# A change to a kernel

A Trainium2 kernel in raw Bass. Each change is traced through the code before it is run; then its result is given, and at the end why.

## The inputs

From the reference program:

~~~python
kernel_name = 'mk_conv_attn_hybrid_d2_conv_nchw128_622d8a'
~~~

The reference program's inputs, by name, type and shape:

~~~text
x: float32 [32, 128, 28, 28]
L0_conv_w_shift1: float32 [128, 128, 3, 3]
L0_conv_w_add1: float32 [128, 128, 3, 3]
L0_conv_bn1_gamma: float32 [128]
L0_conv_bn1_beta: float32 [128]
L0_conv_w_shift2: float32 [128, 128, 3, 3]
L0_conv_w_add2: float32 [128, 128, 3, 3]
L0_conv_bn2_gamma: float32 [128]
L0_conv_bn2_beta: float32 [128]
L1_attn_W: float32 [384, 128]
L1_attn_b: float32 [384]
L1_ffn_router_w: float32 [128, 8]
L1_ffn_router_b: float32 [8]
L1_ffn_expert_w: float32 [8, 128, 128]
L1_ffn_expert_b: float32 [8, 128]
~~~

## The kernel

This version passes the check below. Parts that the changes do not touch are left out, as marked.

~~~python
import numpy as np
import concourse.bass as bass
from concourse import mybir
from contextlib import ExitStack
F32 = mybir.dt.float32
U32 = mybir.dt.uint32
ALU = mybir.AluOpType
ACT = mybir.ActivationFunctionType
AX = mybir.AxisListType
C = 128
H = W = 28
HP, WP = H + 2, W + 2
# ... lines 13 to 23 left out
PER_GROUP = C // GROUPS
JS = 2
STEPS = PER_GROUP // JS
ACT_TAPS = 4
ACT_SLOTS, DVE_SLOTS = 5, 6
TILES = (
# ... lines 30 to 37 left out
def plan():
# ... lines 39 to 41 left out
    first, last = [len(TILES[0])] * JS, [0] * JS
    for q in range(len(TILES[0])):
        quad = []
        for g in range(GROUPS):
# ... lines 46 to 56 left out
            first[p], last[p] = min(first[p], q), max(last[p], q)
# ... lines 58 to 62 left out
    return quads, act, dve, first, last
# ... lines 64 to 75 left out
    before = []
# ... lines 77 to 86 left out
def adder_layer(nc, name, chunks, load_chunk, norm, w_shift, w_add, store, stats_out):
    ctx = ExitStack()
    with ctx:
        def sb(n, shape, dt=F32):
            return ctx.enter_context(nc.sbuf_tensor(f"{name}_{n}", shape, dt))
        def sem(n):
            return ctx.enter_context(nc.semaphore(f"{name}_{n}"))
# ... lines 94 to 112 left out
        psum = ctx.enter_context(nc.psum_tensor(f"{name}_psum", [C, 8, 512], F32))
        dist = psum[:, 0:BANKS, 0:BANK_PIX]
        piece_ps = psum[:, BANKS, 0:PIECE_PIX]
# ... lines 116 to 149 left out
        def over_chunks(eng, body):
            if chunks > 2:
                with eng.Fori(0, chunks // 2 - 1) as i:
# ... lines 153 to 156 left out
        def over_steps(eng, first, last, step):
            with eng.Fori(first, last) as jj:
# ... lines 159 to 161 left out
        def _(sp):
            sp.dma_start(wraw, w_shift).then_inc(weights_in, 16)
            sp.dma_start(wadd[:].rearrange("p g j t -> p (g j t)"), w_add).then_inc(weights_in, 16)
            sp.sem_inc(stored, 16 * store.dmas)
# ... lines 166 to 169 left out
            def chunk_io(c, parity, last_pair):
# ... lines 171 to 174 left out
                sp.sem_inc(passed, 1)
# ... lines 176 to 180 left out
        def _(pool):
# ... lines 182 to 192 left out
            def normalise(c):
                if norm is None:
                    return
                scale, shift = norm
                x = inner(xin)
                pool.wait_ge(input_in, 16 * LOADS * (c + 1))
                pool.sem_inc(passed, 1)
                pool.tensor_scalar(x, x, scale, shift, ALU.mult, ALU.add).then_inc(normed, 1)
                pool.wait_ge(normed, c * NORM_STEPS + 1)
                pool.sem_inc(passed, 1)
                pool.tensor_scalar(x, x, 0.0, None, ALU.max).then_inc(normed, 1)
            def stage(c, jj):
                for p in range(JS):
                    pool.wait_ge(quads_done, (c * STEPS + jj) * QUADS + LAST_QUAD[p] + 1)
                    pool.sem_inc(passed, 1)
# ... lines 208 to 213 left out
            def chunk_help(c, parity, more):
# ... lines 215 to 221 left out
                src = window(y[parity], ACT_TAPS)
                for n in range(BOX_STEPS):
                    if n:
                        pool.wait_ge(boxed, c * BOX_STEPS + n)
                        src = rows_of(box[:, :])
                    pool.tensor_tensor(rows_of(box[:, :]), src, window(y[parity], ACT_TAPS + 1 + n), ALU.add)\
# ... lines 228 to 231 left out
        def _(dve):
            dve.sem_inc(dve_kept, N_DVE_BANKS)
            dve.sem_inc(counted, BANKS)
# ... lines 235 to 242 left out
            link(dve.scalar_tensor_tensor(wbit, wpow, float(np.sqrt(np.float32(2))), wmag, ALU.mult, ALU.is_lt))
            link(dve.scalar_tensor_tensor(wpow, wbit, 1.0, wpow, ALU.add, ALU.mult))
            link(dve.scalar_tensor_tensor(wpow, wmag, THRESHOLD, wpow, ALU.is_ge, ALU.mult))
# ... lines 246 to 248 left out
            link(dve.tensor_tensor(wflat, wraw, wpow, ALU.add))
            link(dve.tensor_reduce(wsum_taps[:, :], wadd[:, :, :, ACT_TAPS:TAPS].rearrange("p g j t -> p (g j) t"),
                                   axis=AX.X, op=ALU.add))
            dve.wait_ge(wsum_done, 1)
            link(dve.tensor_copy(wsum[:, :], psum[:, BANKS, 0:1]))
# ... lines 254 to 258 left out
            def body(c, parity, more, jj):
                u = c * STEPS + jj
                sums = 0
                for t, (q, p, g, taps) in enumerate(DVE_PLAN):
# ... lines 263 to 268 left out
                    for tap in taps[1:]:
# ... lines 270 to 272 left out
                        ins = dve.scalar_tensor_tensor(tile, window(y[parity], tap), w_now[:, p, g, tap:tap + 1], tile,
                                                       ALU.max, ALU.add)
# ... lines 275 to 279 left out
            def chunk_work(c, parity, more):
                dve.wait_ge(piece_kept, BANKS + c * STEPS)
                dve.sem_inc(passed, 1)
                over_steps(dve, 0, STEPS, lambda jj: body(c, parity, more, jj))
                for b in range(1, BANKS, 2):
                    dve.wait_ge(sums_done, c * BANKS + b + 1)
                    dve.tensor_scalar(box[:, b * BANK_PIX:(b + 1) * BANK_PIX], dist[:, b, :], wsum[:, 0:1], None, ALU.add)\
# ... lines 287 to 296 left out
        def _(act):
            def body(c, parity, jj):
                u = c * STEPS + jj
                for t, (q, p, g, (tap,)) in enumerate(ACT_PLAN):
# ... lines 301 to 303 left out
                    act.activation(rows_of(act_ring[:, ACT_SLOT[t], :]), window(y[parity], tap), ACT.Abs,
                                   bias=w_now[:, p, g, tap:tap + 1], scale=-1.0).then_inc(act_tiles, 1)
            def chunk_work(c, parity, more):
                act.wait_ge(piece_kept, BANKS + c * STEPS)
                act.sem_inc(passed, 1)
                over_steps(act, 0, STEPS, lambda jj: body(c, parity, jj))
                for b in range(0, BANKS, 2):
                    act.wait_ge(sums_done, c * BANKS + b + 1)
                    act.activation(box[:, b * BANK_PIX:(b + 1) * BANK_PIX], dist[:, b, :], ACT.Identity,
                                   bias=wsum[:, 0:1], scale=1.0).then_inc(act_kept, 1)
            act.sem_inc(act_kept, N_ACT_BANKS)
# ... lines 315 to 318 left out
        def _(pe):
            pe.sem_inc(quads_done, QUADS)
            pe.wait_ge(cleared, 8)
            pe.wait_ge(wstep, 10)
            pe.matmul(psum[:, BANKS, 0:1], wsum_taps[:, :], ones[:, 0:1], start=True, stop=True).then_inc(wsum_done, 1)
            pe.wait_ge(wstep, 11)
            def piece(ps, row0, rows):
                for tap in range(TAPS):
                    last = pe.matmul(rows_of(ps), wq[:, tap, :], window(xin, tap, row0, rows),
                                     start=(tap == 0), stop=(tap == TAPS - 1))
                last.then_inc(piece_done, 1)
            def input_ready(c):
                if norm is None:
# ... lines 332 to 337 left out
            def body(c, parity, more, jj):
                u = c * STEPS + jj
                for q, quad in enumerate(QUAD_PLAN):
# ... lines 341 to 349 left out
                    for b in range(BANKS):
                        for g, (t, is_act, p) in enumerate(quad):
                            tile = act_ring[:, ACT_SLOT[t], :] if is_act else dve_ring[:, DVE_SLOT[t], :]
                            last = pe.matmul(dist[PER_GROUP * g:PER_GROUP * (g + 1), b, :],
# ... lines 354 to 356 left out
                    last.then_inc(quads_done, 1)
# ... lines 358 to 370 left out
                              stop=True, skip_group_check=True).then_inc(sums_done, 1)
            over_chunks(pe, chunk_work)
TOK = H * W
TT = 112
NT = TOK // TT
# ... lines 376 to 381 stand in the diff
DEN_EPS = 1e-6
def batch_norm_scale(nc, name, stats, gamma, beta, scale, shift):
    with (
        nc.sbuf_tensor(f"{name}_mv", [C, 2], F32) as mv,
        nc.sbuf_tensor(f"{name}_gb", [C, 2], F32) as gb,
        nc.sbuf_tensor(f"{name}_half", [C, 1], F32) as half,
        nc.sbuf_tensor(f"{name}_rstd", [C, 1], F32) as rstd,
        nc.semaphore(f"{name}_params_in") as params_in,
        nc.semaphore(f"{name}_mv_ready") as mv_ready,
        nc.semaphore(f"{name}_half_ready") as half_ready,
        nc.semaphore(f"{name}_rstd_ready") as rstd_ready,
        nc.semaphore(f"{name}_scaled") as scaled,
        nc.Block() as block,
    ):
# ... lines 396 to 400 left out
        def _(pool):
            pool.memset(half[:], -0.5).then_inc(half_ready, 1)
            pool.wait_ge(half_ready, 1)
            pool.wait_ge(mv_ready, 2)
            pool.tensor_tensor(rstd[:], mv[:, 1:2], half[:], ALU.pow).then_inc(rstd_ready, 1)
        @block.vector
        def _(dve):
            dve.bn_aggr(mv[:], stats[:].rearrange("p n s -> p (n s)")).then_inc(mv_ready, 1)
            dve.wait_ge(mv_ready, 1)
            dve.tensor_scalar(mv[:, 1:2], mv[:, 1:2], BN_EPS, None, ALU.add).then_inc(mv_ready, 1)
            dve.wait_ge(rstd_ready, 1)
            dve.wait_ge(params_in, 32)
            dve.tensor_tensor(scale, gb[:, 0:1], rstd[:], ALU.mult).then_inc(scaled, 1)
            dve.wait_ge(scaled, 1)
            dve.tensor_tensor(shift, mv[:, 0:1], scale, ALU.mult).then_inc(scaled, 1)
            dve.wait_ge(scaled, 2)
            dve.tensor_tensor(shift, gb[:, 1:2], shift, ALU.subtract).then_inc(scaled, 1)
def token_layer(nc, images, conv_image, x_image, scale, shift, wqkv, b_qkv, b_v, router_w, router_b,
                expert_w, expert_b, out_image):
    ctx = ExitStack()
    with ctx:
        def sb(n, shape, dt=F32):
            return ctx.enter_context(nc.sbuf_tensor(f"t_{n}", shape, dt))
        def sem(n):
            return ctx.enter_context(nc.semaphore(f"t_{n}"))
        ident = sb("ident", [C, C])
        causal = sb("causal", [TT, TT])
        minus_half = sb("minus_half", [TT, NT])
        rank = sb("rank", [TT, E])
# ... lines 430 to 435 stand in the diff
        w_expert = sb("w_expert", [C, E * C])
        bias_expert = sb("bias_expert", [NT * E, NT * C])
        conv_in = sb("conv_in", [C, TOK])
        x_in = sb("x_in", [C, TOK])
        pre = sb("pre", [C, TOK])
# ... lines 441 to 447 left out
        norm_a_ch = sb("norm_a_ch", [C, TOK])
        low = [sb(f"low_{s}", [C, TOK]) for s in "qk"]
# ... lines 450 to 452 left out
        v_tok = sb("v_tok", [TT, NT, V1])
# ... lines 454 to 457 left out
        t2 = sb("t2", [TT, NT, C])
# ... lines 459 to 463 left out
        norm_b_ch = sb("norm_b_ch", [C, TOK])
        prob = sb("prob", [TT, NT, E])
        work = sb("work", [TT, NT, E])
        mask1 = sb("mask1", [TT, NT, E])
        mask2 = sb("mask2", [TT, NT, E])
# ... lines 469 to 474 stand in the diff
        def by_channels(bank):
            return [(slice(0, SPLIT), psum[:, bank, 0:SPLIT]), (slice(SPLIT, TOK), psum[:, bank + 1, 0:TOK - SPLIT])]
        def ch_tile(bank, t):
            return psum[:, bank + t // PER_BANK, (t % PER_BANK) * TT:(t % PER_BANK + 1) * TT]
        def by_tokens(bank):
            return psum[0:TT, bank:bank + 2, :].rearrange("p b (t c) -> p (b t) c", c=C)[:, 0:NT, :]
        def tok_tile(bank, t):
            return psum[0:TT, bank + t // PER_BANK, (t % PER_BANK) * C:(t % PER_BANK + 1) * C]
        def score_tile(t):
            return psum[0:TT, t // PER_BANK, (t % PER_BANK) * TT:(t % PER_BANK + 1) * TT]
        def state_tile(t):
            return psum[:, 2 + t // O_BANK, (t % O_BANK) * V1:(t % O_BANK + 1) * V1]
        def o_tile(t):
            return psum[0:TT, t // O_BANK, (t % O_BANK) * V1:(t % O_BANK + 1) * V1]
        def cols(t):
            return slice(t * TT, (t + 1) * TT)
        T01, B23, EXPERTS, B67 = 0, 2, 4, 6
        logits_ps = psum[0:TT, B67, 0:NT * E].rearrange("p (t e) -> p t e", e=E)
        gate_ps = psum[0:NT * E, B67 + 1, 0:TT]
        consts_in = sem("consts_in")
        const_made = sem("const_made")
        const_sum = sem("const_sum")
        loaded = sem("loaded")
        pre_ready = sem("pre_ready")
# ... lines 499 to 507 left out
        qk_ps = sem("qk_ps")
        low_ready = sem("low_ready")
        exp_ready = sem("exp_ready")
        qk_ready = sem("qk_ready")
        v_ps = sem("v_ps")
        v_ready = sem("v_ready")
# ... lines 514 to 524 left out
        rstd_b_ready = sem("rstd_b_ready")
        norm_b_ready = sem("norm_b_ready")
        norm_b_ps = sem("norm_b_ps")
        norm_b_ch_ready = sem("norm_b_ch_ready")
        logits_made = sem("logits_made")
        gate_step = sem("gate_step")
# ... lines 531 to 550 stand in the diff
            def load(n):
                sp.dma_start(conv_in[:, :], conv_image(n)).then_inc(loaded, 16)
                sp.dma_start(x_in[:, :], x_image(n)).then_inc(loaded, 16)
            def keep(n):
                sp.wait_ge(out_ch_ready, n + 2)
                sp.dma_start(out_image(n), out_ch[:, :]).then_inc(out_stored, 16)
            sp.sem_inc(out_stored, 16)
            load(0)
            sp.dma_start(w_qkv[:].rearrange("p s c -> p (s c)"), wqkv).then_inc(consts_in, 16)
            sp.dma_start(bias_qk[:, :], b_qkv).then_inc(consts_in, 16)
            sp.dma_start(bias_v[:, :], b_v).then_inc(consts_in, 16)
            sp.dma_start(w_router[:, :], router_w).then_inc(consts_in, 16)
            sp.dma_start(bias_router[:, :], router_b).then_inc(consts_in, 16)
            sp.dma_start(w_expert[:, :], expert_w).then_inc(consts_in, 16)
            sp.wait_ge(const_made, 8)
            for t in range(NT):
# ... lines 567 to 577 stand in the diff
        CONSTS = 16 * (6 + NT)
        @block.gpsimd
        def _(pool):
            pool.memset(ident[:], 0.0).then_inc(const_made, 1)
            pool.memset(causal[:], 1.0).then_inc(const_made, 1)
            pool.memset(minus_half[:], -0.5).then_inc(const_made, 1)
            pool.memset(bias_expert[:], 0.0).then_inc(const_made, 1)
            pool.memset(v_tok[:, :, C:V1], 1.0).then_inc(const_made, 1)
            pool.memset(rank[:], 1.0).then_inc(const_made, 1)
            pool.wait_ge(const_made, 6)
            pool.affine_select(out=ident[:], in_=ident[:], compare_op=ALU.not_equal, fill=1.0, base=0,
# ... lines 589 to 591 left out
            for e in range(E - 1):
                pool.memset(rank[:, e:e + 1], float(E - e)).then_inc(const_made, 1)
            def rstd(n, stat, mv, var, var_made, out, ready):
                pool.wait_ge(stat, 2 * NT * (n + 1))
                pool.sem_inc(passed, 1)
                pool.tensor_scalar(var[:], mv[:, :, 1], LN_EPS, None, ALU.add).then_inc(var_made, 1)
                pool.wait_ge(var_made, n + 1)
                pool.tensor_tensor(out[:], var[:], minus_half[:], ALU.pow).then_inc(ready, 1)
            def rstd_of_a(n):
# ... lines 601 to 610 stand in the diff
                dve.wait_ge(loaded, 32 * (n + 1))
                dve.scalar_tensor_tensor(pre[:, :], conv_in[:, :], scale, x_in[:, :], ALU.mult, ALU.add)\
                    .then_inc(pre_ready, 1)
            def stats(n, src, st, mv, stat):
                for t in range(NT):
                    dve.bn_stats(st[:, t, :], src[:, t, :]).then_inc(stat, 1)
                for t in range(NT):
                    if t == 0:
                        dve.wait_ge(stat, 2 * NT * n + NT)
                        dve.sem_inc(passed, 1)
                    dve.bn_aggr(mv[:, t, :], st[:, t, :]).then_inc(stat, 1)
            def normalise(src, mv, rstd, out, ready):
                for t in range(NT):
                    last = dve.tensor_scalar(out[:, t, :], src[:, t, :], mv[:, t, 0:1], rstd[:, t:t + 1],
                                             ALU.subtract, ALU.mult)
                last.then_inc(ready, 1)
            def a_stats(n):
                dve.wait_ge(t_tok_ready, n + 1)
                stats(n, t_tok, st_a, mv_a, stat_a)
# ... lines 630 to 641 stand in the diff
                    for at, ps in by_channels(bank):
                        last = dve.scalar_tensor_tensor(qk[s][:, at], ps, bias_qk1[:, s:s + 1], low[s][:, at],
                                                        ALU.add, ALU.max)
# ... lines 645 to 651 stand in the diff
                dve.wait_ge(score_ps, n + 1)
                mask = causal[:, :].rearrange("p (o c) -> p o c", o=1)
                for t, k in ((0, PER_BANK), (PER_BANK, NT - PER_BANK)):
                    last = dve.tensor_tensor(score[:, t:t + k, :],
                                             psum[0:TT, t // PER_BANK, 0:k * TT].rearrange("p (t c) -> p t c", c=TT),
                                             mask.broadcast_to((TT, k, TT)), ALU.mult)
                last.then_inc(score_ready, 1)
            def a_state(n):
                dve.wait_ge(state_ps, n + 1)
                dve.tensor_copy(state[:, 1, :], state_tile(0)).then_inc(state_step, 1)
                for t in range(2, NT):
                    dve.wait_ge(state_step, (NT - 1) * n + t - 1)
                    dve.tensor_tensor(state[:, t, :], state_tile(t - 1), state[:, t - 1, :], ALU.add)\
                        .then_inc(state_step, 1)
            def a_out(n):
                dve.wait_ge(o_ps, n + 1)
                full = psum[0:TT, 0:2, 0:O_BANK * V1].rearrange("p b (t c) -> p b t c", c=V1)[:, :, :, C:V1]
                dve.tensor_scalar(den[:, 0:6].rearrange("p (b t o) -> p b t o", b=2, o=1), full, DEN_EPS, None, ALU.add)\
                    .then_inc(den_step, 1)
                dve.tensor_scalar(den[:, 6:7], o_tile(6)[:, C:V1], DEN_EPS, None, ALU.add).then_inc(den_step, 1)
                dve.wait_ge(den_step, 3 * n + 2)
                dve.reciprocal(rden[:, :], den[:, 0:NT]).then_inc(den_step, 1)
                dve.wait_ge(den_step, 3 * n + 3)
                for t in range(NT):
                    last = dve.scalar_tensor_tensor(t2[:, t, :], o_tile(t)[:, 0:C], rden[:, t:t + 1], t_tok[:, t, :],
                                                    ALU.mult, ALU.add)
                last.then_inc(t2_ready, 1)
            def b_stats(n):
                dve.wait_ge(t2_ready, n + 1)
                stats(n, t2, st_b, mv_b, stat_b)
            def b_norm(n):
                dve.wait_ge(rstd_b_ready, n + 1)
                normalise(t2, mv_b, rstd_b, norm_b, norm_b_ready)
            def b_router(n):
                at = [0]
                def step(ins):
                    at[0] += 1
                    ins.then_inc(gate_step, 1)
                    dve.wait_ge(gate_step, GATE_STEPS * n + at[0])
                def per_expert(x):
                    return x.rearrange("p (t o) -> p t o", o=1).broadcast_to((TT, NT, E))
                ranks = rank[:, :].rearrange("p (o e) -> p o e", o=1).broadcast_to((TT, NT, E))
                biases = bias_router[:, :].rearrange("p (o e) -> p o e", o=1).broadcast_to((TT, NT, E))
                some, first, second, total = (top[:, i, :] for i in range(4))
                def highest(out, x):
                    step(dve.tensor_reduce(out, x[:, :, :], axis=AX.X, op=ALU.max))
                dve.wait_ge(logits_made, n + 1)
                step(dve.tensor_tensor(prob[:, :, :], logits_ps, biases, ALU.add))
                highest(some, prob)
                step(dve.tensor_tensor(prob[:, :, :], prob[:, :, :], per_expert(some), ALU.subtract))
                dve.wait_ge(prob_exp, n + 1)
                step(dve.tensor_reduce(total, prob[:, :, :], axis=AX.X, op=ALU.add))
                step(dve.reciprocal(total, total))
                step(dve.tensor_tensor(prob[:, :, :], prob[:, :, :], per_expert(total), ALU.mult))
                for value, mask in ((first, mask1), (second, mask2)):
                    highest(value, prob)
                    step(dve.tensor_tensor(work[:, :, :], prob[:, :, :], per_expert(value), ALU.is_equal))
                    step(dve.tensor_tensor(work[:, :, :], work[:, :, :], ranks, ALU.mult))
                    highest(some, work)
                    step(dve.tensor_tensor(mask[:, :, :], work[:, :, :], per_expert(some), ALU.is_equal))
                    if mask is mask1:
                        step(dve.scalar_tensor_tensor(prob[:, :, :], mask[:, :, :], -2.0, prob[:, :, :], ALU.mult, ALU.add))
                step(dve.tensor_tensor(total, first, second, ALU.add))
                step(dve.reciprocal(total, total))
                step(dve.tensor_tensor(first, first, total, ALU.mult))
                step(dve.tensor_tensor(second, second, total, ALU.mult))
                step(dve.tensor_tensor(gate[:, :, :], mask1[:, :, :], per_expert(first), ALU.mult))
                step(dve.tensor_tensor(work[:, :, :], mask2[:, :, :], per_expert(second), ALU.mult))
# ... lines 720 to 777 stand in the diff
                act.wait_ge(pre_ready, n + 1)
                act.activation(t_ch[:, :], pre[:, :], ACT.Relu, bias=shift, scale=1.0).then_inc(t_ch_ready, 1)
            def a_t_tok(n):
                act.wait_ge(t_ps, n + 1)
                act.copy(t_tok[:, :, :], by_tokens(T01)).then_inc(t_tok_ready, 1)
            def keep_channels(out, bank, made, at_least, ready):
                act.wait_ge(made, at_least)
                for at, ps in by_channels(bank):
                    last = act.copy(out[:, at], ps)
                last.then_inc(ready, 1)
# ... lines 788 to 796 stand in the diff
            def b_norm(n):
                keep_channels(norm_b_ch, B67, norm_b_ps, n + 1, norm_b_ch_ready)
            def b_prob(n):
                act.wait_ge(gate_step, GATE_STEPS * n + 3)
                act.activation(prob[:, :, :], prob[:, :, :], ACT.Exp).then_inc(prob_exp, 1)
# ... lines 802 to 834 stand in the diff
                pe.wait_ge(ready, at_least)
                for t in range(NT):
                    last = pe.transpose(ch_tile(bank, t), src[:, t, :], ident[0:TT, 0:TT])
                last.then_inc(made, 1)
            def to_tokens(src, bank, made):
                for t in range(NT):
                    last = pe.transpose(tok_tile(bank, t), src[:, cols(t)], ident[:, :])
                last.then_inc(made, 1)
            def a_t(n):
                pe.wait_ge(t_ch_ready, n + 1)
                if not isinstance(n, int) or n > 0:
                    pe.wait_ge(t2_ready, n)
                to_tokens(t_ch, T01, t_ps)
            def a_norm(n):
                to_channels(norm_a, B23, norm_a_ready, n + 1, norm_a_ps)
            def a_qk(n):
                pe.wait_ge(norm_a_ch_ready, n + 1)
                for s, bank in ((0, T01), (1, B23)):
                    for at, ps in by_channels(bank):
# ... lines 854 to 871 stand in the diff
            def a_out(n):
                pe.wait_ge(score_ready, n + 1)
                pe.wait_ge(state_step, (NT - 1) * (n + 1))
                for t in range(NT):
                    last = pe.matmul(o_tile(t), score[:, t, :], v_tok[:, t, :], start=True, stop=(t == 0))
                    if t:
                        last = pe.matmul(o_tile(t), q_ch[:, cols(t)], state[:, t, :], start=False, stop=True)
                last.then_inc(o_ps, 1)
            def b_norm(n):
                pe.wait_ge(out_ch_ready, n + 1)
                to_channels(norm_b, B67, norm_b_ready, n + 1, norm_b_ps)
            def b_router(n):
                pe.wait_ge(norm_b_ch_ready, n + 1)
                for t in range(NT):
                    last = pe.matmul(logits_ps[:, t, :], norm_b_ch[:, cols(t)], w_router[:, :], start=True, stop=True)
                last.then_inc(logits_made, 1)
            def b_gates(n):
# ... lines 889 to 940 stand in the diff
        self.x = x
    def __call__(self, sp, xin, chunk, done):
        view = xin[:].rearrange("p (h n) w -> p h n w", n=IMGS)
        for n in range(IMGS):
            sp.dma_start(view[:, 1:1 + H, n, 1:1 + W],
# ... lines 946 to 968 left out
def build(nc, x, w_shift1, w_add1, gamma1, beta1, w_shift2, w_add2, gamma2, beta2, wqkv, b_qkv, b_v, router_w,
          router_b, expert_w, expert_b, out):
    images = x.shape[0]
    chunks = images // IMGS
    kept1 = nc.dram_tensor("kept1", (chunks, C, PIX), F32).ap()
    kept2 = nc.dram_tensor("kept2", (images, C, TOK), F32).ap()
    def image_of(t):
        return lambda n: t[bass.ds(n, 1)].rearrange("o c x -> (o c) x")
    with (
        nc.sbuf_tensor("stats1", [C, chunks * BANKS, 6], F32) as stats1,
        nc.sbuf_tensor("stats2", [C, chunks * BANKS, 6], F32) as stats2,
        nc.sbuf_tensor("bn1", [C, 2], F32) as bn1,
        nc.sbuf_tensor("bn2", [C, 2], F32) as bn2,
    ):
# ... lines 983 to 987 left out
        token_layer(nc, images, image_of(kept2), image_of(x.rearrange("n c h w -> n c (h w)")), bn2[:, 0:1],
                    bn2[:, 1:2], wqkv, b_qkv, b_v.broadcast_to((TT, C)), router_w, router_b.broadcast_to((TT, E)),
                    expert_w, expert_b, image_of(out.rearrange("n c h w -> n c (h w)")))
def kernel(x, L0_conv_w_shift1, L0_conv_w_add1, L0_conv_bn1_gamma, L0_conv_bn1_beta, L0_conv_w_shift2,
# ... lines 992 to 1001 left out
    arrays = {
# ... lines 1003 to 1009 left out
        "router_w": L1_ffn_router_w, "router_b": np.asarray(L1_ffn_router_b).reshape(1, E),
        "expert_w": np.asarray(L1_ffn_expert_w).transpose(1, 0, 2).reshape(C, E * C), "expert_b": L1_ffn_expert_b,
# ... lines 1012 to 1018 left out
~~~

## The check

Each version is built for the chip and then run in the instruction-level simulator with its race detector on. The run must end, and the outputs must be finite and agree with the reference within bounds. A version can fail by a data race, a semaphore race, a deadlock, NaN or inf, wrong values, a read of memory that it has not written, or a refusal by the build. The simulator fills memory that was never written with NaN and refuses most reads of bytes that still belong to an earlier tile. The race detector takes semaphore waits and drains, with what follows from them, as order. Queue order serves between TensorE's matmuls and transposes, except in the row-tile case below; on another engine it does not order a compute instruction's write after an earlier compute instruction's read, whatever the distance. It also counts as data races, when nothing orders them, two engines on one PSUM bank and 32-partition quadrant, reads included; two matmuls from different row tiles of one tiling mode into one bank and quadrant; and two Pool instructions in which different Q7 cores both read or both write the same 16 partitions, the cores being counted from each operand's start partition. A wait on an engine's compute instruction covers its earlier compute instructions. Most reads of SBUF or PSUM bytes last written under another tensor's name are refused, padding included.

## Change 1, to the kernel above

~~~diff
--- before.py
+++ after.py
@@ -376,6 +376,9 @@
 PER_BANK = 4
 SPLIT = PER_BANK * TT
 E = 8
+ACT_E = 3
+DVE_E = E - ACT_E
+DVE_AT = (PER_BANK - ACT_E, DVE_E)
 V1 = C + 1
 O_BANK = 3
 LN_EPS = 1e-5
@@ -430,6 +433,7 @@
         w_qkv = sb("w_qkv", [C, 3, C])
         bias_qk = sb("bias_qk", [C, 3])
         bias_qk1 = sb("bias_qk1", [C, 3])
+        minus_bias = sb("minus_bias", [C, 3])
         bias_v = sb("bias_v", [TT, C])
         w_router = sb("w_router", [C, E])
         bias_router = sb("bias_router", [TT, E])
@@ -469,6 +473,7 @@
         top = sb("top", [TT, 4, NT])
         gate = sb("gate", [TT, NT, E])
         gate_t = sb("gate_t", [NT * E, TT])
+        scaled = sb("scaled", [TT, NT, ACT_E, C])
         t3 = sb("t3", [TT, NT, C])
         out_ch = sb("out_ch", [C, TOK])
         psum = ctx.enter_context(nc.psum_tensor("t_psum", [C, 8, 512], F32))
@@ -531,20 +536,26 @@
         prob_exp = sem("prob_exp")
         gate_t_made = sem("gate_t_made")
         gate_t_ready = sem("gate_t_ready")
-        bias_made = sem("bias_made")
         expert_made = sem("expert_made")
         acc_step = sem("acc_step")
+        scaled_ready = sem("scaled_ready")
         out_ps = sem("out_ps")
         out_ch_ready = sem("out_ch_ready")
         out_stored = sem("out_stored")
         passed = sem("passed")
         GATE_STEPS = 24
-        ACC_STEPS = NT * (E + 1)
-        def pipelined(eng, attention_first, both, experts_last):
-            attention_first(0)
-            with eng.Fori(0, images - 1) as i:
-                both(i + 1, i)
-            experts_last(images - 1)
+        ACC_STEPS = NT * DVE_E
+        def pipelined(eng, pre, phase1, phase2):
+            pre(0)
+            phase1(0, None)
+            phase2(0, None, 1)
+            phase1(1, 0)
+            with eng.Fori(0, images - 2) as i:
+                phase2(i + 1, i, i + 2)
+                phase1(i + 2, i + 1)
+            phase2(images - 1, images - 2, None)
+            phase1(None, images - 1)
+            phase2(None, images - 1, None)
         block = ctx.enter_context(nc.Block())
         @block.sync
         def _(sp):
@@ -567,11 +578,10 @@
                 sp.dma_start(bias_expert[t * E:(t + 1) * E, t * C:(t + 1) * C], expert_b).then_inc(consts_in, 16)
             sp.wait_ge(pre_ready, 1)
             load(1)
-            if images > 2:
-                with sp.Fori(0, images - 2) as i:
-                    sp.wait_ge(pre_ready, i + 2)
-                    load(i + 2)
-                    keep(i)
+            with sp.Fori(0, images - 2) as i:
+                sp.wait_ge(pre_ready, i + 2)
+                load(i + 2)
+                keep(i)
             keep(images - 2)
             keep(images - 1)
             sp.wait_ge(out_stored, 16 * (images + 1))
@@ -601,10 +611,16 @@
                 rstd(n, stat_a, mv_a, var_a, var_a_made, rstd_a, rstd_a_ready)
             def rstd_of_b(n):
                 rstd(n, stat_b, mv_b, var_b, var_b_made, rstd_b, rstd_b_ready)
-            def both(a, b):
-                rstd_of_b(b)
-                rstd_of_a(a)
-            pipelined(pool, rstd_of_a, both, rstd_of_b)
+            def pre(n):
+                pass
+            def phase1(c, a):
+                if a is not None:
+                    rstd_of_b(a)
+                if c is not None:
+                    rstd_of_a(c)
+            def phase2(a, b, c):
+                pass
+            pipelined(pool, pre, phase1, phase2)
         @block.vector
         def _(dve):
             def a_pre(n):
@@ -630,12 +646,6 @@
             def a_norm(n):
                 dve.wait_ge(rstd_a_ready, n + 1)
                 normalise(t_tok, mv_a, rstd_a, norm_a, norm_a_ready)
-            def a_low(n):
-                for s, bank in ((0, T01), (1, B23)):
-                    dve.wait_ge(qk_ps, 2 * n + s + 1)
-                    for at, ps in by_channels(bank):
-                        last = dve.tensor_scalar(low[s][:, at], ps, bias_qk[:, s:s + 1], 0.0, ALU.add, ALU.min)
-                    last.then_inc(low_ready, 1)
             def a_elu(n):
                 for s, bank in ((0, T01), (1, B23)):
                     dve.wait_ge(exp_ready, 2 * n + s + 1)
@@ -645,7 +655,7 @@
                     last.then_inc(qk_ready, 1)
             def a_v(n):
                 dve.wait_ge(v_ps, n + 1)
-                dve.tensor_tensor(v_tok[:, :, 0:C], by_tokens(T01),
+                dve.tensor_tensor(v_tok[:, :, 0:C], by_tokens(EXPERTS),
                                   bias_v[:, :].rearrange("p (o c) -> p o c", o=1).broadcast_to((TT, NT, C)), ALU.add)\
                     .then_inc(v_ready, 1)
             def a_scores(n):
@@ -720,58 +730,55 @@
                 step(dve.tensor_tensor(gate[:, :, :], gate[:, :, :], work[:, :, :], ALU.add))
                 assert at[0] == GATE_STEPS
             def b_tile(n, t):
-                for e in range(E):
-                    if e % PER_BANK == 0:
+                for e in range(ACT_E, E):
+                    if e == ACT_E or e % PER_BANK == 0:
                         dve.wait_ge(expert_made, 2 * NT * n + 2 * t + e // PER_BANK + 1)
-                    if e:
-                        dve.wait_ge(acc_step, ACC_STEPS * n + (E + 1) * (t + 1) + e)
-                    src = t3 if e else t2
+                    if e > ACT_E:
+                        dve.wait_ge(acc_step, ACC_STEPS * n + DVE_E * (t + 1) + e - ACT_E)
+                    src = t3 if e > ACT_E else t2
                     dve.scalar_tensor_tensor(
                         t3[:, t, :], psum[0:TT, EXPERTS + e // PER_BANK, (e % PER_BANK) * C:(e % PER_BANK + 1) * C],
                         gate[:, t, e:e + 1], src[:, t, :], ALU.mult, ALU.add).then_inc(acc_step, 1)
-                dve.wait_ge(acc_step, ACC_STEPS * n + (E + 1) * (t + 1) + E)
-                if t == 0:
-                    dve.wait_ge(bias_made, n + 1)
-                dve.tensor_tensor(t3[:, t, :], tok_tile(B67, t), t3[:, t, :], ALU.add).then_inc(acc_step, 1)
-            def attention(n):
-                a_pre(n)
-                a_stats(n)
-                a_norm(n)
-                a_low(n)
-                a_elu(n)
-                a_v(n)
-                a_scores(n)
-                a_state(n)
-                a_out(n)
-            def both(a, b):
-                a_pre(a)
-                b_stats(b)
-                a_stats(a)
-                b_norm(b)
-                a_norm(a)
-                b_router(b)
-                a_low(a)
-                b_tile(b, 0)
-                a_elu(a)
-                a_v(a)
-                b_tile(b, 1)
-                a_scores(a)
-                a_state(a)
-                for t in range(2, NT):
-                    b_tile(b, t)
-                a_out(a)
-            def experts(n):
-                b_stats(n)
-                b_norm(n)
-                b_router(n)
-                for t in range(NT):
-                    b_tile(n, t)
-            dve.sem_inc(acc_step, E + 1)
+            def phase1(c, a):
+                if a is not None:
+                    b_stats(a)
+                if c is not None:
+                    a_stats(c)
+                if a is not None:
+                    b_norm(a)
+                if c is not None:
+                    a_norm(c)
+                if a is not None:
+                    b_router(a)
+                if c is not None:
+                    a_v(c)
+                    a_elu(c)
+            def phase2(a, b, c):
+                if b is not None:
+                    b_tile(b, 0)
+                if a is not None:
+                    a_scores(a)
+                if b is not None:
+                    b_tile(b, 1)
+                if a is not None:
+                    a_state(a)
+                if b is not None:
+                    for t in range(2, 4):
+                        b_tile(b, t)
+                if c is not None:
+                    a_pre(c)
+                if b is not None:
+                    for t in range(4, NT):
+                        b_tile(b, t)
+                if a is not None:
+                    a_out(a)
+            dve.sem_inc(acc_step, DVE_E)
             dve.wait_ge(consts_in, CONSTS)
             dve.wait_ge(const_made, 8 + E - 1)
             dve.tensor_scalar(bias_qk1[:, :], bias_qk[:, :], 1.0, None, ALU.add).then_inc(const_sum, 1)
-            dve.wait_ge(const_sum, 1)
-            pipelined(dve, attention, both, experts)
+            dve.tensor_scalar(minus_bias[:, :], bias_qk[:, :], -1.0, None, ALU.mult).then_inc(const_sum, 1)
+            dve.wait_ge(const_sum, 2)
+            pipelined(dve, a_pre, phase1, phase2)
         @block.scalar
         def _(act):
             def a_relu(n):
@@ -788,9 +795,14 @@
             def a_norm(n):
                 keep_channels(norm_a_ch, B23, norm_a_ps, n + 1, norm_a_ch_ready)
             def a_exp(n):
+                for s, bank in ((0, T01), (1, B23)):
+                    act.wait_ge(qk_ps, 2 * n + s + 1)
+                    for at, ps in by_channels(bank):
+                        last = act.activation(low[s][:, at], ps, ACT.Relu, bias=minus_bias[:, s:s + 1], scale=-1.0)
+                    last.then_inc(low_ready, 1)
                 for s in range(2):
                     act.wait_ge(low_ready, 2 * n + s + 1)
-                    act.activation(low[s][:, :], low[s][:, :], ACT.Exp).then_inc(exp_ready, 1)
+                    act.activation(low[s][:, :], low[s][:, :], ACT.Exp, scale=-1.0).then_inc(exp_ready, 1)
             def a_k(n):
                 act.wait_ge(k_ps, n + 1)
                 act.copy(k_tok[:, :, :], by_tokens(B23)).then_inc(k_tok_ready, 1)
@@ -802,33 +814,47 @@
             def b_gate(n):
                 act.wait_ge(gate_t_made, n + 1)
                 act.copy(gate_t[:, :], gate_ps).then_inc(gate_t_ready, 1)
+            def b_tile(n, t):
+                act.wait_ge(expert_made, 2 * NT * n + 2 * t + 1)
+                for e in range(ACT_E):
+                    last = act.activation(scaled[:, t, e, :], psum[0:TT, EXPERTS, e * C:(e + 1) * C], ACT.Identity, bias=0.0,
+                                          scale=gate[:, t, e:e + 1])
+                last.then_inc(scaled_ready, 1)
             def b_out(n):
                 act.wait_ge(out_stored, 16 * (n + 1))
                 keep_channels(out_ch, B67, out_ps, n + 1, out_ch_ready)
-            def attention(n):
-                a_relu(n)
-                a_t_tok(n)
-                a_norm(n)
-                a_exp(n)
-                a_k(n)
-            def both(a, b):
-                a_relu(a)
-                a_t_tok(a)
-                b_norm(b)
-                a_norm(a)
-                b_prob(b)
-                b_gate(b)
-                a_exp(a)
-                a_k(a)
-                b_out(b)
-            def experts(n):
-                b_norm(n)
-                b_prob(n)
-                b_gate(n)
-                b_out(n)
+            def phase1(c, a):
+                if c is not None:
+                    a_t_tok(c)
+                if a is not None:
+                    b_norm(a)
+                if c is not None:
+                    a_norm(c)
+                if a is not None:
+                    b_prob(a)
+                if c is not None:
+                    a_exp(c)
+                if a is not None:
+                    b_gate(a)
+            def phase2(a, b, c):
+                if b is not None:
+                    b_tile(b, 0)
+                if a is not None:
+                    a_k(a)
+                if b is not None:
+                    for t in range(1, 4):
+                        b_tile(b, t)
+                if c is not None:
+                    a_relu(c)
+                if b is not None:
+                    for t in range(4, NT):
+                        b_tile(b, t)
+                    b_out(b)
             act.sem_inc(out_ch_ready, 1)
+            act.sem_inc(scaled_ready, 1)
+            act.wait_ge(const_sum, 2)
             act.preload_act_table(ACT.Exp)
-            pipelined(act, attention, both, experts)
+            pipelined(act, a_relu, phase1, phase2)
         @block.tensor
         def _(pe):
             def to_channels(src, bank, ready, at_least, made):
@@ -854,18 +880,19 @@
                         last = pe.matmul(ps, w_qkv[:, s, :], norm_a_ch[:, at], start=True, stop=True)
                     last.then_inc(qk_ps, 1)
             def a_v(n):
-                pe.wait_ge(qk_ready, 2 * n + 1)
                 for t in range(NT):
-                    last = pe.matmul(tok_tile(T01, t), norm_a_ch[:, cols(t)], w_qkv[:, 2, :], start=True, stop=True)
+                    last = pe.matmul(tok_tile(EXPERTS, t), norm_a_ch[:, cols(t)], w_qkv[:, 2, :], start=True, stop=True)
                 last.then_inc(v_ps, 1)
+            def a_k(n):
                 pe.wait_ge(qk_ready, 2 * n + 2)
                 to_tokens(k_ch, B23, k_ps)
             def a_scores(n):
-                pe.wait_ge(v_ready, n + 1)
                 for t in range(NT):
                     last = pe.matmul(score_tile(t), k_ch[:, cols(t)], q_ch[:, cols(t)], start=True, stop=True)
                 last.then_inc(score_ps, 1)
+            def a_state(n):
                 pe.wait_ge(k_tok_ready, n + 1)
+                pe.wait_ge(v_ready, n + 1)
                 for t in range(NT - 1):
                     last = pe.matmul(state_tile(t), k_tok[:, t, :], v_tok[:, t, :], start=True, stop=True)
                 last.then_inc(state_ps, 1)
@@ -889,52 +916,68 @@
                 pe.wait_ge(gate_step, GATE_STEPS * (n + 1))
                 pe.sem_inc(passed, 1)
                 pe.transpose(gate_ps, gate[:, :, :].rearrange("p t e -> p (t e)"), ident[0:TT, 0:TT]).then_inc(gate_t_made, 1)
-                pe.wait_ge(gate_t_ready, n + 1)
-                for b, k in ((0, PER_BANK), (1, NT - PER_BANK)):
-                    last = pe.matmul(psum[0:TT, B67 + b, 0:k * C], gate_t[:, :],
-                                     bias_expert[:, b * PER_BANK * C:(b * PER_BANK + k) * C], start=True, stop=True)
-                last.then_inc(bias_made, 1)
             def b_experts(n, t):
                 for half in range(2):
-                    pe.wait_ge(acc_step, ACC_STEPS * n + (E + 1) * t + PER_BANK * (half + 1))
+                    if half == 0:
+                        pe.wait_ge(scaled_ready, NT * n + t + 1)
+                    if DVE_AT[half]:
+                        pe.wait_ge(acc_step, ACC_STEPS * n + DVE_E * t + DVE_AT[half])
                     pe.matmul(psum[0:TT, EXPERTS + half, :], norm_b_ch[:, cols(t)],
-                              w_expert[:, half * PER_BANK * C:(half + 1) * PER_BANK * C], start=True, stop=True)                        .then_inc(expert_made, 1)
-            def b_out(n):
-                to_channels(t3, B67, acc_step, ACC_STEPS * (n + 1) + E + 1, out_ps)
-            def attention(n):
-                a_t(n)
-                a_norm(n)
-                a_qk(n)
-                a_v(n)
-                a_scores(n)
-                a_out(n)
-            def both(a, b):
-                a_t(a)
-                b_norm(b)
-                a_norm(a)
-                b_router(b)
-                a_qk(a)
-                b_gates(b)
-                b_experts(b, 0)
-                a_v(a)
-                b_experts(b, 1)
-                a_scores(a)
-                b_experts(b, 2)
-                b_experts(b, 3)
-                a_out(a)
-                for t in range(4, NT):
-                    b_experts(b, t)
-                b_out(b)
-            def experts(n):
-                b_norm(n)
-                b_router(n)
-                b_gates(n)
-                for t in range(NT):
-                    b_experts(n, t)
-                b_out(n)
+                              w_expert[:, half * PER_BANK * C:(half + 1) * PER_BANK * C], start=True, stop=True)\
+                        .then_inc(expert_made, 1)
+            def b_sum(n, t):
+                if t == 0:
+                    pe.wait_ge(gate_t_ready, n + 1)
+                pe.matmul(ch_tile(B67, t), bias_expert[:, t * C:(t + 1) * C], gate_t[:, :], start=True, stop=False)
+                pe.wait_ge(scaled_ready, NT * n + t + 2)
+                for e in range(ACT_E):
+                    pe.matmul(ch_tile(B67, t), scaled[:, t, e, :], ident[0:TT, 0:TT], start=False, stop=False)
+                pe.wait_ge(acc_step, ACC_STEPS * n + DVE_E * (t + 2))
+                last = pe.matmul(ch_tile(B67, t), t3[:, t, :], ident[0:TT, 0:TT], start=False, stop=True)
+                if t == NT - 1:
+                    last.then_inc(out_ps, 1)
+            def pre(n):
+                pass
+            def phase1(c, a):
+                if c is not None:
+                    a_t(c)
+                if a is not None:
+                    b_norm(a)
+                if c is not None:
+                    a_norm(c)
+                if a is not None:
+                    b_router(a)
+                if c is not None:
+                    a_qk(c)
+                    a_v(c)
+                if a is not None:
+                    b_gates(a)
+            def phase2(a, b, c):
+                if a is not None:
+                    pe.wait_ge(v_ready, a + 1)
+                if b is not None:
+                    b_experts(b, 0)
+                if a is not None:
+                    a_k(a)
+                    a_scores(a)
+                if b is not None:
+                    b_experts(b, 1)
+                if a is not None:
+                    a_state(a)
+                if b is not None:
+                    b_sum(b, 0)
+                    b_experts(b, 2)
+                    b_sum(b, 1)
+                if a is not None:
+                    a_out(a)
+                if b is not None:
+                    for t in range(3, NT):
+                        b_experts(b, t)
+                        b_sum(b, t - 1)
+                    b_sum(b, NT - 1)
             pe.wait_ge(consts_in, CONSTS)
             pe.wait_ge(const_made, 8 + E - 1)
-            pipelined(pe, attention, both, experts)
+            pipelined(pe, pre, phase1, phase2)
 class ImageLoads:
     dmas = IMGS
     def __init__(self, x):
~~~

### Trace

1. Hunks in diff order.
 - Constants: `ACT_E = 3`, `DVE_E = 5`, `DVE_AT = (1, 5)`.
 - New SBUF: `minus_bias` [128,3], and `scaled` [112,7,3,128], which is 10752 bytes per partition.
 - Semaphores: `bias_made` removed, `scaled_ready` added, `ACC_STEPS` becomes 35, and `pipelined` gets pre, phase1 and phase2.
 - SP: the guard around its `Fori` is dropped.
 - Pool: `rstd_of_b`, then `rstd_of_a`, in phase1.
 - DVE: `a_low` removed; `a_v` reads banks 4 and 5; `b_tile` covers e = 3..7; `minus_bias` computed; order changed.
 - ACT: two Relus into `low`, Exp with scale -1, new `b_tile` for e = 0..2 from bank 4, `const_sum` wait.
 - PE: `a_v` into banks 4 and 5, `a_k` and `a_state` split out, `b_experts` waits changed, `b_sum` accumulates into banks 6 and 7.

2. SP and input order. `load(1)` follows `pre_ready` 1, and the loop then does `load(i + 2)` after `pre_ready` i+2, followed by `keep(i)`. DVE does a_pre(i+2) in phase2(i+1, i, i+2), and ACT does b_out(i) at the end of the same phase, so `keep(i)` is fed. On the last trip load(images-1) is issued before its a_pre. Only one load is in flight, since each waits for the previous a_pre. Does `pre` get overwritten early? a_pre(1) follows a_stats(0), which waits on `t_tok_ready` 1, an increment ACT makes after its Relu. Covered.

3. The low/exp arithmetic. `low = Relu(-ps - bias)` equals -min(ps+bias, 0), and Exp with scale -1 restores exp(min). The value matches what `a_low` fed before. `minus_bias` is written by DVE before `const_sum` reaches 2, and ACT runs `act.wait_ge(const_sum, 2)`. In banks 0 to 3, could DVE's `a_elu` collide with ACT's Relu reads? ACT reads all four banks before the first `exp_ready`, and `a_elu` waits for `exp_ready` 2n+1. No overlap. Overwriting `low` in c is behind `qk_ps`, whose chain passes through stat_a(c), which DVE issues after a_elu(c-1).

4. V in banks 4 and 5. PE a_v(c) comes after b_sum(b, 6), which waited `scaled_ready` 7n+8 and `acc_step` 35n+40. The totals after image n are 1+7(n+1) and 5+35(n+1), so both are complete and all reads of the expert banks are done. PE then waits `v_ready` a+1 before b_experts(b, 0). Old `v_tok` readers finished before `o_ps`, on which DVE's a_out waited. This move holds.

5. Banks 0 to 3 in phase2. PE `a_k` waits `qk_ready` 2n+2, covering the elu reads of both bank pairs; `a_scores` follows it in queue. `a_state` waits `k_tok_ready`, covering ACT's read of banks 2 and 3. `a_out` waits `score_ready` and all six state steps. The next a_t waits `t2_ready`, covering o_tile(6) in bank 2. Ordered throughout.

6. Expert counts.
 - For image n and tile t, half 0 waits `acc_step` 35n+5t+1, which is the previous tile's e = 3 step (5 initial + 5(t-1) + 1). Half 1 waits 35n+5t+5, all of the previous tile.
 - With n=0, t=0 these are 1 and 5, met by the initial 5. With t=6 they are 31 and 35.
 - DVE's own wait for e=4 is 35n+5(t+1)+1, which is e=3 done.
 - `scaled_ready` for half 0 is 7n+t+1, meaning the previous tile's ACT reads are done.
 Writes after reads are therefore guarded.

7. Who reads bank 4 between the PE write and the next one? Expert e sits in bank `EXPERTS + e // PER_BANK`, so e = 0, 1, 2 and 3 all sit in bank 4, partitions 0 to 111.
 - ACT: `act.wait_ge(expert_made, 2 * NT * n + 2 * t + 1)`, then `psum[0:TT, EXPERTS, e * C:(e + 1) * C]` for e = 0..2, columns 0 to 383.
 - DVE: for e = 3, `if e == ACT_E or ...` waits `expert_made` at 14n + 2t + 3 // 4 + 1 = 14n+2t+1, then reads bank 4, columns 384 to 511.
 With n=0, t=0 both wait for `expert_made` 1. With t=3 both wait for 7, and with t=6 both wait for 13.

8. Is there an edge between those two reads? DVE's b_tile waits only on `expert_made` and `acc_step`; no DVE line printed there waits on `scaled_ready`. ACT's b_tile waits only on `expert_made`. PE waits for both sets of reads only before the following tile's half 0 or in b_sum, which orders later work and not the pair itself. Could the half 1 matmul separate them? No, since DVE's e=3 needs only half 0. The columns are disjoint, but the Trainium skill's PSUM page says that two engines on one bank and quadrant collide even for read against read and disjoint columns. The check counts the same pair as a race. The pair is unordered in every tile of every image, first in phase2(1, 0, 2), or its `Fori` trip.

9. The b_sum accumulation. Bias: lhsT `bias_expert` [56,128] and rhs `gate_t` [56,112] give [128,112]. The scaled and t3 terms are [112,128] against a 112 identity, the same shape. Each group closes before the next `start=True` clears the bank's bits, so earlier sums keep their data. `gate_ps` in bank 7 was read before `gate_t_ready`, which b_sum(0) waits for. `scaled[:, t]` is awaited by 7n+t+2, and t3 by 35n+5(t+2). Final values look right.

10. Reuse across images. The `gate` overwrite in b_router(a) follows `logits_made`, which PE issues after its last `scaled_ready` wait, so ACT has finished with the scale operand. `t3` and `scaled` are rewritten only after `expert_made` of the next image, behind the last b_sum. a_out(a) rewrites `t2` after b_tile(b, 6), whose e=4 wait covers the e=3 read. out_ch_ready n+1 guards banks 6 and 7 before the next b_norm. No cycle of waits shows: each phase's order on PE, ACT and DVE feeds the next engine. The Identity activation with an SBUF pointer scale is a legal operand form.

11. Weighing. Counts, arithmetic and buffer reuse are consistent, and no deadlock or bad operand appears. The new split puts three experts on ACT and the fourth, in the same bank, on DVE behind the same semaphore value. That pair is unordered on every schedule, so the forecast is a PSUM bank race between ACT and DVE on bank 4.

Verdict before the run: it fails with a data race (chance of passing: 4 in 100).

### Result

The version failed with a data race.

~~~text
PsumBankConflict: PSUM bank conflict (core 0): Activation READ(t_psum) and the earlier DVE READ(t_psum) both use PSUM bank 4, partitions 0-31, and nothing orders them: the earlier instruction is DVE instruction #10790 and engine Activation is only synchronized with DVE instructions through #10785.
Prior Instruction I-9783 : DVE TensorScalarPtr wait:S[t_expert_made]>=R[DVE_tmp_9780] out=[dt.float32@t_t3_set:[[896, 112], [1, 128]]] in=[dt.float32@t_psum_set+2432:[[4096, 112], [1, 128]], dt.float32@t_gate_set+3:[[56, 112], [1, 1]], dt.float32@t_t2_set:[[896, 112], [1, 128]]] op0=AluOpType.mult reverse0=False op1=AluOpType.add reverse1=False apply_transpose=False is_tensor_scalar_addr=False is_scalar_tensor_tensor=True is_tensor_tensor_scan=False negate_second_output=False  update:S[t_acc_step]++1
Current Instruction I-10489 : ACT Activation wait:S[t_expert_made]>=R[Activation_tmp_10486] out=[dt.float32@t_scaled_set:[[2688, 112], [1, 128]]] in=[dt.float32@t_psum_set+2048:[[4096, 112], [1, 128]], 0, dt.float32@t_gate_set:[[56, 112], [1, 1]], 0] func=ActivationFunctionType.Identity 
~~~

## Trying a fix

Steps 7 and 8 found this pair: in bank 4, DVE's e = 3 read (`t_psum_set+2432`, I-9783) and ACT's e = 0 read (`+2048`, I-10489). `ACT_E = 3` splits the bank. A split at `PER_BANK` gives each bank one reader and needs no extra wait.

~~~diff
--- before.py
+++ after.py
@@ -377,5 +377,5 @@
 SPLIT = PER_BANK * TT
 E = 8
-ACT_E = 3
+ACT_E = 4
 DVE_E = E - ACT_E
 DVE_AT = (PER_BANK - ACT_E, DVE_E)
~~~

ACT now reads only bank 4 and DVE only bank 5. `DVE_E` becomes 4, `DVE_AT` (0, 4) and `ACC_STEPS` 28; half 0 then needs only `scaled_ready`, and half 1 waits 28n+4t+4. `b_sum` and the initial increment follow the constants. `scaled` grows by 3584 bytes per partition, which likely fits although some allocations are left out. A second fault hidden behind the first remains the main risk; the other bank handovers appear ordered. Chance of passing: 88 in 100.

The patched version passed the check.

The run confirms that the wider `scaled` fits, and the check found no second fault; the patched version was not run on a chip. It cures the fault and adds no wait: the expert split stays, with four experts on each engine. "gives each bank one reader" and "ACT now reads only bank 4 and DVE only bank 5" hold for `b_tile` alone, since DVE's `a_v` still reads both through `by_tokens(EXPERTS)`. That read is ordered against ACT's reads by PE's `scaled_ready` waits before `a_v` and its `v_ready` wait before `b_experts(b, 0)`.

## Why change 1 failed

The deciding rule is in the check above and in the Trainium skill's PSUM page: two engines that access one bank and quadrant at the same time collide, even read against read on disjoint columns, and the check refuses such a pair when nothing orders it. Before the change DVE alone read the expert banks, so no second reader needed an order.

A chip would be harmed when the reads overlap: the skill page reports status 1004 and mostly wrong data for colliding readers. Not run here.

The trace in hindsight. Steps 7 and 8 decided it, and the message bears them out.

Recounted: 10752 bytes for `scaled`; half 0 waits 35n+5t+1, giving 1 at t=0 and 31 at t=6 for n=0; closing totals 7n+8 and 35n+40.

To carry over. When work on PSUM is split between two engines, compute the bank and the 32-partition quadrants of every slice that each engine reads or writes. If slices of two engines share a bank and quadrant, look for a wait, or a chain of waits through other engines, that puts one access after the other. A shared wait on the producer alone gives no such order.
